# A change to a kernel

A Trainium2 kernel in Tile. Each change is traced through the code before it is run; then its result is given, and at the end why.

## The inputs

From the reference program:

~~~python
kernel_name = 'mk_decoder_preln_d4_seqx_r8_8dcc5b'
~~~

The reference program's inputs, by name, type and shape:

~~~text
x: float32 [4, 512, 128]
ctx_1024: float32 [4, 77, 128]
mask_BxS2_bk0: bool [4, 77]
L0_attn_W_attn: float32 [128, 384]
L0_attn_b_attn: float32 [384]
L0_attn_W_proj: float32 [128, 128]
L0_attn_b_proj: float32 [128]
L0_attn_temperature: float32 [1]
L0_xattn_Wk: float32 [128, 128]
L0_xattn_Wv: float32 [128, 128]
L0_xattn_bv: float32 [128]
L0_xattn_Wq: float32 [128, 128]
L0_xattn_bq: float32 [128]
L0_xattn_Wo: float32 [128, 128]
L0_xattn_bo: float32 [128]
L0_ffn_gate_w: float32 [16, 128]
L0_ffn_gate_bias: float32 [16]
L0_ffn_Wg: float32 [16, 64, 128]
L0_ffn_Wu: float32 [16, 64, 128]
L0_ffn_Wd: float32 [16, 128, 64]
L0_ffn_Ws_g: float32 [128, 128]
L0_ffn_Ws_u: float32 [128, 128]
L0_ffn_Ws_d: float32 [128, 128]
L1_attn_wq: float32 [128, 128]
L1_attn_wk: float32 [128, 128]
L1_attn_wv: float32 [128, 128]
L1_attn_wo: float32 [128, 128]
L1_attn_bo: float32 [128]
L1_xattn_w_sim: float32 [384]
L1_xattn_b_sim: float32 [1]
L1_xattn_W_qv: float32 [512, 128]
L1_xattn_b_qv: float32 [128]
L1_ffn_router_w: float32 [64, 128]
L1_ffn_e_bias: float32 [64]
L1_ffn_gate_w: float32 [64, 128, 64]
L1_ffn_up_w: float32 [64, 128, 64]
L1_ffn_down_w: float32 [64, 64, 128]
L1_ffn_sh_gate_w: float32 [128, 256]
L1_ffn_sh_up_w: float32 [128, 256]
L1_ffn_sh_down_w: float32 [256, 128]
L2_attn_W: float32 [128, 384]
L2_xattn_rms_scale: float32 [128]
L2_xattn_q_w: float32 [4, 128, 32]
L2_xattn_kv_w: float32 [2, 1, 128, 32]
L2_xattn_out_w: float32 [4, 32, 128]
L2_ffn_Wq: float32 [16, 128, 64]
L2_ffn_Wk: float32 [16, 128, 64]
L2_ffn_Wv: float32 [16, 8, 128, 64]
L2_ffn_Wo: float32 [16, 8, 64, 128]
L2_ffn_Wsel_v: float32 [16, 8, 128]
L2_ffn_Wsel_o: float32 [16, 8, 128]
L2_ffn_ln1_g: float32 [128]
L2_ffn_ln1_b: float32 [128]
L2_ffn_ln2_g: float32 [128]
L2_ffn_ln2_b: float32 [128]
L2_ffn_W1: float32 [128, 512]
L2_ffn_b1: float32 [512]
L2_ffn_W2: float32 [512, 128]
L2_ffn_b2: float32 [128]
L3_attn_Wq: float32 [128, 128]
L3_attn_Wk: float32 [128, 128]
L3_attn_Wv: float32 [128, 128]
L3_xattn_w_q: float32 [128, 1024]
L3_xattn_w_k: float32 [128, 1024]
L3_xattn_w_v: float32 [128, 1024]
L3_xattn_w_o: float32 [1024, 128]
L3_ffn_gate_w: bfloat16 [32, 128]
L3_ffn_bias: float32 [32]
L3_ffn_W1: bfloat16 [32, 128, 64]
L3_ffn_W3: bfloat16 [32, 128, 64]
L3_ffn_W2: bfloat16 [32, 64, 128]
L3_ffn_sw1: bfloat16 [64, 128]
L3_ffn_sw3: bfloat16 [64, 128]
L3_ffn_sw2: bfloat16 [128, 64]
~~~

## The kernel

This version passes the check below. Parts that the changes do not touch are left out, as marked.

~~~python
import math
from contextlib import ExitStack
import ml_dtypes
import numpy as np
import concourse.bacc as bacc
import concourse.bass as bass
import concourse.tile as tile
from concourse import bass_isa, mybir
from concourse.bass_utils import run_bass_kernel_spmd
from concourse.masks import make_identity
F32 = mybir.dt.float32
BF16 = mybir.dt.bfloat16
# ... lines 13 to 18 left out
P = 128
B, S, D = 4, 512, 128
NT = B * S // P
TB = S // P
L = 77
BIG = 1.0e30
# ... lines 25 to 27 left out
UNITS = 3
GROUPS = ((0, 1), (2, 3))
class Pack:
    def __init__(self):
        self.parts, self.at, self.n = [], {}, 0
    def add(self, name, a):
# ... lines 34 to 36 left out
        self.parts.append(a)
        self.n += a.shape[1]
    def array(self):
        out = np.zeros((P, self.n), self.parts[0].dtype)
        for (rows, at, cols), a in zip(self.at.values(), self.parts):
# ... lines 42 to 56 left out
def expert_packs(packs, stage, wg, wu, wd, sg, su, sd):
# ... lines 58 to 60 left out
    parts = -(-len(units) // UNITS)
    for k in range(parts):
        p = packs[f"{stage}.{k}"] = Pack()
        for u in range(k * len(units) // parts, (k + 1) * len(units) // parts):
# ... lines 65 to 71 left out
def in_parts(a, n):
    out = []
    for _ in range(n):
        out.append(a.astype(ml_dtypes.bfloat16))
        a = a - out[-1].astype(np.float32)
    return out
def position_rows():
# ... lines 79 to 83 left out
    for i, part in enumerate(in_parts(slopes, 3)):
        for j, at in enumerate(in_parts(pos, 2)):
            q[2 * i + j], k[2 * i + j] = part[:, None], at[None, :]
    for i, part in enumerate(in_parts(-slopes[:, None] * pos[None, :], 3)):
        q[6 + i], k[6 + i] = part, 1.0
    k[24:27] = 1.0
    return q.reshape(24, 16 * S), k.reshape(27, 4 * S)
def pack_all(inp):
# ... lines 92 to 108 left out
    one, zero = np.ones((32, S), f32), np.zeros((32, S), f32)
    p.add("cos", np.tile(np.concatenate([c, c, one]), (2, 1)))
# ... lines 111 to 128 left out
    p = packs["s1"] = Pack()
# ... lines 130 to 180 left out
    for hp in range(8):
        h = slice(2 * hp, 2 * hp + 2)
# ... lines 183 to 203 left out
    packs["l3_xattn.o"].add("o", inp["L3_xattn_w_o"].reshape(8, P, D).transpose(1, 0, 2))
    p = packs["s5"] = Pack()
    p.add("gate_bias", rep(inp["L3_ffn_bias"]))
    p = packs["s5.gate"] = Pack()
    p.add("gate", inp["L3_ffn_gate_w"].T)
    expert_packs(
        packs, "l3_ffn",
        pairs_in(inp["L3_ffn_W1"]), pairs_in(inp["L3_ffn_W3"]), pairs_out(inp["L3_ffn_W2"]),
        inp["L3_ffn_sw1"].T, inp["L3_ffn_sw3"].T, inp["L3_ffn_sw2"].T,
    )
    return packs
class Weights:
    def __init__(self, t, at):
        self.t, self.at = t, at
    def __getitem__(self, name):
        rows, at, cols = self.at[name]
        return self.t[:rows, at : at + cols]
class Net:
    SLOTS, SLOT = 4, 1280
    def __init__(self, ctx, tc, packs, dram, feed):
        self.tc, self.nc = tc, tc.nc
# ... lines 225 to 230 stand in the diff
        nc = self.nc
        pool = lambda name, bufs, **kw: ctx.enter_context(tc.tile_pool(name=name, bufs=bufs, **kw))
        self.keep = pool("keep", 1)
        self.wpool = pool("weights", self.SLOTS)
        self.small = pool("small", 4)
        self.away = pool("away", 1, space=bass.MemoryType.DRAM)
        k = self.keep
        self.x = k.tile([P, NT, D], F32, name="x")
        self.xn = k.tile([P, NT, D], F32, name="xn")
        self.xT = k.tile([P, NT * P], F32, name="xT")
        xin = dram["x"].rearrange("(t p) d -> p t d", p=P)
        fetch = lambda b: nc.sync.dma_start(self.x[:, TB * b : TB * b + TB, :], xin[:, TB * b : TB * b + TB, :])
        fetch(0)
        self.want(0)
        self.const = self.load("const", k, "const")
        self.want(1)
        for b in range(1, B):
            fetch(b)
        self.ident = k.tile([P, P], F32, name="ident")
        make_identity(nc, self.ident)
        self.ones = k.tile([P, P], F32, name="ones")
        nc.gpsimd.memset(self.ones, 1.0)
        self.identb = k.tile([P, P], BF16, name="identb")
        nc.vector.tensor_copy(self.identb, self.ident)
        self.causal = k.tile([P, P], BF16, name="causal")
        nc.gpsimd.memset(self.causal, 0.0)
        nc.gpsimd.affine_select(
            out=self.causal, in_=self.causal, pattern=[[-1, P]], compare_op=ALU.is_ge,
            fill=-BIG, base=0, channel_multiplier=1,
# ... lines 260 to 264 left out
    def banks(self, ctx, **tags):
        assert sum(tags.values()) <= 8
        self.ps = ctx.enter_context(self.tc.tile_pool(name="ps", bufs=1, space=PSUM, reuse_waits="tile"))
# ... lines 268 to 270 left out
        return self.ps.tile(list(shape), dt, tag=tag, name=tag, bufs=self.tags[tag])
# ... lines 272 to 277 left out
    def load(self, name, pool, tag, cols=None):
        at, n = self.packs[name]
        src = self.dram[name]
        t = pool.tile([P, cols or n], F32, tag=tag, name="w_" + name.replace(".", "_"))
        cast = src.dtype != F32
        (self.nc.gpsimd if cast else self.nc.sync).dma_start(t[:, :n], src)
        return Weights(t, at)
    def want(self, i):
        while len(self.loaded) <= min(i, len(self.feed) - 1):
            self.loaded.append(self.load(self.feed[len(self.loaded)], self.wpool, "w", self.SLOT))
    def pack(self, i, name):
        if name in self.stay:
            return self.stay[name]
        assert self.feed[i] == name, (self.feed[i], name)
        self.want(i)
        return self.loaded[i]
    def weave(self, dense, chain=(), every=1.0, lead=0):
        chain, due = iter(chain), -lead
        for _ in dense:
            due += 1
            while due >= every:
                next(chain, None)
                due -= every
        for _ in chain:
            pass
    def turns(self, *chains):
        chains = [iter(c) for c in chains]
        while chains:
            for c in list(chains):
                try:
# ... lines 308 to 313 stand in the diff
                if 0 <= r - lag < len(items):
                    phase(*items[r - lag])
                    yield
    def dot(self, out, *pairs):
        for i, (lhsT, rhs) in enumerate(pairs):
            self.nc.tensor.matmul(out, lhsT=lhsT, rhs=rhs, start=i == 0, stop=i == len(pairs) - 1)
    def move(self, out, in_):
        self.turn ^= 1
        if self.turn:
            self.nc.vector.tensor_copy(out, in_)
        else:
            self.nc.scalar.copy(out, in_)
    def tt(self, out, a, b, op):
        self.nc.vector.tensor_tensor(out, a, b, op)
    def tokens(self, b):
        return self.xT[:, b * S : (b + 1) * S]
    def tile_of(self, t):
        return self.xT[:, t * P : (t + 1) * P]
    def rows_of(self, a, b):
        return a[:, TB * b : TB * b + TB, :]
    def add_rows(self, b, ps):
# ... lines 335 to 343 left out
    def rsqrt(self, out, var, eps):
# ... lines 345 to 350 left out
        for _ in range(3):
# ... lines 352 to 369 left out
    def norm(self, b, rms=False):
        nc = self.nc
        mv = self.moments(lambda j: self.x[:, TB * b + j, :], TB, self.small, "ln")
        yield
        rstd = self.small.tile([P, TB], F32, tag="rstd", name="rstd")
        self.rsqrt(rstd, mv[:, :, 1], 1e-5)
        if rms:
            r, s = (self.small.tile([P, TB], F32, tag="rms", name="rms") for _ in range(2))
            self.tt(r, rstd, rstd, ALU.mult)
            self.tt(r, r, mv[:, :, 1], ALU.mult)
            self.rsqrt(s, r, 1e-6)
            self.tt(rstd, rstd, s, ALU.mult)
        yield
        nmr = self.small.tile([P, TB], F32, tag="nmr", name="nmr")
        self.scaled_rows(self.rows_of(self.xn, b), self.rows_of(self.x, b), mv, rstd, nmr)
        yield
        t = self.sm((P, TB, P))
        for j in range(TB):
            nc.tensor.transpose(t[:, j, :], self.xn[:, TB * b + j, :], self.ident)
        nc.scalar.copy(self.tokens(b), t.rearrange("p j t -> p (j t)"))
        yield
    def less_maxima(self, ps, n, pool, bufs, m=None):
        nc = self.nc
        if m is None:
# ... lines 394 to 396 left out
        self.tt(e, ps, m.unsqueeze(2).to_broadcast([P, n, L]), ALU.subtract)
        return e
    def over_sums(self, e, n, pool, bufs):
# ... lines 400 to 403 left out
        nc.gpsimd.tensor_tensor(e, e, r.unsqueeze(2).to_broadcast([P, n, L]), ALU.mult)
    def keys_first4(self, ins, pool, bufs):
        nc = self.nc
        t = self.sm((P, 4, P))
        for j, a in enumerate(ins):
# ... lines 409 to 412 left out
    def add_bias(self, b, bias):
        xs = self.rows_of(self.x, b)
        self.nc.gpsimd.tensor_tensor(xs, xs, bias.unsqueeze(1).to_broadcast([P, TB, D]), ALU.add)
    def top2(self, v, pool, tag, bufs=1):
# ... lines 417 to 422 left out
        while h > 1:
# ... lines 424 to 432 left out
    def router(self, group, W, E, pool, m):
        nc = self.nc
        n = TB * len(group)
        one = lambda shape, name: pool.tile(shape, F32, tag=name, name=name, bufs=1)
        ps = self.sm((P, n, E))
        for t in range(n):
            self.dot(ps[:, t, :], (self.tile_of(TB * group[0] + t), W["gate"]))
        m["sig"], m["sb"] = one([P, n, E], "sig"), one([P, n, E + 8], "sb")
# ... lines 441 to 443 left out
        self.tt(m["sb"][:, :, :E], m["sig"], W["gate_bias"].unsqueeze(1).to_broadcast([P, n, E]), ALU.add)
        yield
    def allowed_groups(self, sb, G, TG, pool):
# ... lines 447 to 449 left out
        one = lambda shape, name: pool.tile(shape, F32, tag=name, name=name, bufs=1)
# ... lines 451 to 453 left out
        gs = one([P, T, G], "gs")
        self.tt(gs.unsqueeze(3), hi, lo, ALU.add)
        other = gs.unsqueeze(2).to_broadcast([P, T, G, G])
        own = gs.unsqueeze(3).to_broadcast([P, T, G, G])
        gt, eq = one([P, T, G, G], "ggt"), one([P, T, G, G], "geq")
# ... lines 459 to 461 left out
        tri = self.const[f"tri{G}"].unsqueeze(1).to_broadcast([P, T, G * G])
# ... lines 463 to 465 left out
        rank = one([P, T, G], "rank")
        nc.vector.tensor_reduce(rank, gt, AX.X, ALU.add)
        yield
        nc.vector.tensor_scalar(rank, rank, float(TG), None, ALU.is_ge)
        nc.vector.tensor_scalar(rank, rank, -BIG, None, ALU.mult)
        self.tt(v, v, rank.unsqueeze(3).to_broadcast([P, T, G, n]), ALU.add)
        yield
    def topk(self, sb, E, k, pool, m):
        nc = self.nc
        T = sb.shape[1]
        one = lambda shape, name: pool.tile(shape, F32, tag=name, name=name, bufs=1)
        m8, hit = one([P, T, 8], "m8"), one([P, T, E + 8], "hit")
# ... lines 478 to 485 left out
        m["hit"] = one([P, T, E], "chosen")
        nc.vector.tensor_scalar(m["hit"], hit[:, :, :E], -PAD, None, ALU.is_equal)
    def scaled(self, w, pool, floor=None, eps=0.0, scale=1.0):
# ... lines 489 to 492 left out
        if floor is not None:
# ... lines 494 to 499 left out
        self.tt(w, w, s.unsqueeze(2).to_broadcast([P, T, E]), ALU.mult)
    def spread(self, w, group, away, pool):
# ... lines 502 to 508 left out
        for i, b in enumerate(group):
# ... lines 510 to 514 left out
            nc.sync.dma_start(away[b], wT)
# ... lines 516 to 529 left out
    def capped(self, b, W, pool, m):
        nc = self.nc
        E = 32
        one = lambda shape, name: pool.tile(shape, F32, tag=name, name=name, bufs=1)
# ... lines 534 to 536 left out
        w = m["w"] = one([P, TB, E], "wf")
# ... lines 538 to 540 left out
        before = one([P, TB, E], "before")
# ... lines 542 to 551 left out
        for t in range(TB):
            self.dot(pp[:, t, :], (self.const["upper"], hit[:, t, :]), (self.ones, before[:, t, :]))
        fits = m["fits"] = one([P, TB, E], "fits")
        nc.vector.scalar_tensor_tensor(fits, pp, float(CAP), hit, ALU.is_lt, ALU.mult)
        self.tt(w, w, fits, ALU.mult)
    def route_dense(self, b, W, pool):
# ... lines 558 to 569 left out
        for j in range(TB):
            nc.tensor.transpose(t[:, j * P : j * P + P], w3[:, j].rearrange("p k e -> p (k e)"), self.identb)
# ... lines 572 to 574 left out
    def route_slots(self, b, W, pool):
# ... lines 576 to 578 left out
        one = lambda shape, name: pool.tile(shape, F32, tag=name, name=name, bufs=1)
        own = lambda shape, dt, name: pool.tile(shape, dt, name=f"{name}{b}", bufs=1)
        yield from self.capped(b, W, pool, m)
        code = one([P, TB, E], "code")
        self.tt(code, m["place"], self.const["slot1"].unsqueeze(1).to_broadcast([P, TB, E]), ALU.add)
        self.tt(code, code, m["fits"], ALU.mult)
        yield
        m8 = one([P, TB, 8], "m8")
# ... lines 587 to 590 left out
        to, none = own([P, TB, K], I32, "to"), one([P, TB, K], "none")
# ... lines 592 to 594 left out
        for t in range(TB):
            nc.scalar.copy(sent[:, t, :, :D], self.xn[:, TB * b + t, :].unsqueeze(1).to_broadcast([P, K, D]))
# ... lines 597 to 601 left out
        same = one([P, TB, K, E], "same")
        wide = lambda a: a.unsqueeze(2).to_broadcast([P, TB, K, E])
        self.tt(same, wide(code), top.unsqueeze(3).to_broadcast([P, TB, K, E]), ALU.is_equal)
# ... lines 605 to 614 left out
    def alone(self, group, put):
        self.tc.declare_no_dep(put.ins, group=group, reason="rows of their own")
        self.tc.add_to_no_dep_group(group, put.ins)
    def empty_slots(self, pool):
        E, K, R = 32, 4, D + 2
        self.slots = self.away.tile([E * CAP, R], F32, name="slots")
        self.back = self.away.tile([3 * S * K, D], F32, name="back")
# ... lines 622 to 626 left out
        self.nc.gpsimd.tensor_copy(self.pick3, rows.unsqueeze(2).to_broadcast([3 * E, E, 64]))
# ... lines 628 to 638 left out
    def slot_experts(self, base, pool):
# ... lines 640 to 642 left out
        for i, (name, _, routed) in enumerate(self.units_of("l3_ffn", None)):
# ... lines 644 to 656 left out
        def inner(q):
            ps = self.bank("f", (P, 4, 2, H))
            xT = st.pop((q, "xT"))
            for e in range(4):
                i, name, u = units[2 * q + e // 2]
                W = self.pack(base + i, name)
# ... lines 663 to 678 left out
        def down(q):
            hT = st.pop((q, "hT"))
            y = pool.tile([P, 2, 2, D], F32, tag="made", name="made", bufs=8)
            ps = [self.bank("s", (P, 2, D)) for _ in range(2)]
            for k in range(2):
                i, name, u = units[2 * q + k]
                for half in range(2):
                    r = slice(64 * half, 64 * half + 64)
                    self.dot(ps[half][:, k, :], (hT[r, k, :], self.pack(base + i, name)["d" + u][r]))
# ... lines 688 to 702 left out
        yield from self.lagged([(q,) for q in range(8)], (inner, 1), (down, 3), (inner_turn, 2), (turn, 0))
# ... lines 704 to 710 left out
    def shared_rows(self, b, W, pool):
        nc = self.nc
        H = D // 2
        pg, pu = (self.bank("f", (P, S)) for _ in range(2))
# ... lines 715 to 720 left out
        ps = self.bank("f", (P, TB, D))
# ... lines 722 to 743 left out
    def weights_in(self, stage, E):
        if stage not in self.chunks:
            self.chunks[stage] = self.away.tile([B, E, S], F32, name=stage + "_w")
        return self.chunks[stage]
    def units_of(self, stage, group):
        names = [n for n in self.packs if n.startswith(stage + ".") and n[-1].isdigit()]
        at = []
        for n in names:
            units = [key[1:] for key in self.packs[n][0] if key[0] == "g"]
            at.append((n, [u for u in units if u[0] == "s"], [u for u in units if u[0] != "s"]))
        return at
    def ffn(self, stage, group, E, base, pool, spread=None):
# ... lines 756 to 758 left out
        away = self.chunks[stage] if not spread else None
        rest = [(b, [int(u) for u in routed]) for blk in blocks for b in group for _, _, routed in blk if routed]
        coming = []
        def chunk():
# ... lines 763 to 766 left out
            for h in range(2):
                first = h * E // 2 + units[0]
                src = away[b, first : first + len(units)].rearrange("e s -> (e s)")
# ... lines 770 to 772 left out
            coming.append(c)
# ... lines 774 to 777 left out
        at = base
        for k, blk in enumerate(blocks):
            Ws = [self.pack(at + i, n) for i, (n, _, _) in enumerate(blk)]
            at += len(blk)
            ahead = at + len(blocks[k + 1]) - 1 if k + 1 < len(blocks) else at + 1
            for b in group:
                units = [(W, u, None) for W, (_, sh, _) in zip(Ws, blk) for u in sh]
                plan = []
                for W, (_, sh, routed) in zip(Ws, blk):
                    plan += [(W, u, None) for u in sh] + [(W, u, i) for i, u in enumerate(routed)]
                acc, cs = {}, {}
                for i, (W, u, in_c) in enumerate(plan):
                    if in_c is not None and spread:
                        if u not in cs:
                            cs.update(spread([v for _, v, in_c in plan[i : i + 2] if in_c is not None]))
                        cu = cs.pop(u)
                    elif in_c is not None:
# ... lines 795 to 804 left out
                    if in_c is not None:
# ... lines 806 to 814 left out
                    self.last.append(down)
                    if len(self.last) > 2:
                        self.last.pop(0)()
                    if b == group[0] and i == 2:
                        self.want(ahead)
                    yield
    def flush(self):
        while self.last:
            self.last.pop(0)()
    def ffn_onto_x(self, stage, b):
        self.add_columns(b, self.sums.pop((stage, b)))
        yield
    def l0_attn(self, pool, W, Wo):
        nc, tc = self.nc, self.tc
        one = lambda shape, name, dt=F32: pool.tile(shape, dt, name=name, bufs=1)
        K1, K2 = 81, 99
        qs = [one([K2, 4, S], f"qs{g}", BF16) for g in range(4)]
        ks = [one([K2, 4, S], f"ks{g}", BF16) for g in range(4)]
        for g in range(4):
            nc.sync.dma_start(qs[g][72:96].rearrange("r h t -> r (h t)"), self.dram["l0_q"][:, g * 4 * S : g * 4 * S + 4 * S])
            nc.sync.dma_start(ks[g][72:99].rearrange("r h t -> r (h t)"), self.dram["l0_k"])
# ... lines 836 to 849 stand in the diff
        at = lambda i: self.ident[:48, 16 * i : 16 * i + 16]
        nc.gpsimd.tensor_tensor(rows, at(0), at(1), ALU.add)
        nc.gpsimd.tensor_tensor(rows, rows, at(2), ALU.add)
        nc.gpsimd.tensor_copy(pick, rows.unsqueeze(2).to_broadcast([48, 16, 32]))
        wp = []
        def biases():
            ps = self.mm((1, D))
            self.dot(ps, *[(Wo["bv"][:, g : g + 1], Wo["wp"][:, g * D : g * D + D]) for g in range(4)])
            br = one([1, D], "br")
            self.tt(br, ps, Wo["bp"], ALU.add)
            wp0 = one([P, D], "wp0")
            nc.vector.tensor_copy(wp0, Wo["wp"][:, :D])
            nc.sync.dma_start(wp0[8:9, :], br)
            wp.extend([wp0] + [Wo["wp"][:, g * D : g * D + D] for g in range(1, 4)])
        items = [(b, g) for b in range(B) for g in range(4)]
        made, ys, stacks = {}, {}, {}
        def project(b):
            xb = self.tokens(b)
            pq, pk = self.mm(), self.mm()
            self.dot(pq, (W["wq"], xb))
            self.dot(pk, (W["wk"], xb))
            q, k = (pool.tile([P, S], F32, tag=n, name=n, bufs=1) for n in "qk")
            nc.vector.tensor_scalar(q, pq, W["bq"], sc, ALU.add, ALU.mult)
            nc.scalar.activation(k, pk, AF.Identity, bias=W["bk"])
            yield
            q3, k5 = pool.tile([P, 3, S], BF16, tag="q3", name="q3"), pool.tile([P, 5, S], BF16, tag="k5", name="k5")
            for a, out in ((q, q3), (k, k5)):
                nc.scalar.copy(out[:, 0], a)
                self.tt(a, a, out[:, 0], ALU.subtract)
            yield
            for a, out in ((q, q3), (k, k5)):
# ... lines 881 to 894 stand in the diff
                self.dot(ps[:, j].rearrange("p h d -> p (h d)"), (self.tile_of(TB * b + j), W["wv"]))
# ... lines 896 to 915 stand in the diff
                )
                nc.vector.tensor_reduce(m[:, i, h0 : h0 + per], ps, AX.X, ALU.max, negate=True)
            return [
                lambda i=i, h0=h0, per=per: unit(i, h0, per)
                for i, per in ((3, 1), (2, 1), (1, 2), (0, 4)) for h0 in range(0, 4, per)
            ]
        def shift(b, g):
            m = made.pop((b, g, "m"))
            d3 = made[b, g, "d"] = pool.tile([P, TB, 4, 3], BF16, tag="d3", name="d3")
            rest = pool.tile([P, TB, 4], F32, tag="d_rest", name="d_rest")
            nc.vector.tensor_copy(d3[..., 0], m)
            self.tt(rest, m, d3[..., 0], ALU.subtract)
            nc.vector.tensor_copy(d3[..., 1], rest)
            self.tt(d3[..., 2], rest, d3[..., 1], ALU.subtract)
        def shift_rows(b, g):
            d3 = made.pop((b, g, "d"))
            t = self.bank("mm", [12, S], BF16)
            for i in range(TB):
                nc.tensor.transpose(t[:, i * P : i * P + P], d3[:, i].rearrange("q h p -> q (h p)"), self.identb)
            rows = pool.tile([12, S], BF16, tag="d_rows", name="d_rows", bufs=2)
            nc.scalar.copy(rows, t)
            for h in range(4):
                nc.sync.dma_start(qs[g][96:99, h, :], rows[3 * h : 3 * h + 3, :])
        def exp_units(b, g):
            es = made[b, g, "e"] = {}
            def unit(j, h0, per):
                n = S - j * P
                if h0 == 0:
                    es[j] = pool.tile([P, 4, n], F32, tag=f"e{j}", name=f"e{j}", bufs=2)
                ps = self.mm((P, per, n))
# ... lines 946 to 958 stand in the diff
            ]
        def values(b, g):
            es = made.pop((b, g, "e"))
            if g == 0:
                ys[b] = pool.tile([P, 4, S], F32, tag="y", name="y", bufs=2)
            po = self.mm()
            for j in range(TB):
                for h in range(4):
                    nc.tensor.matmul(
                        po[32 * h : 32 * h + 32, j * P :], lhsT=vs[b % 2][:, j, 4 * g + h, :], rhs=es[j][:, h, :],
                        start=j == 0, stop=j == TB - 1,
                    )
            nc.scalar.copy(ys[b][:, g, :], po)
        inv = {}
        def sums(b):
            y = ys[b]
            ps = self.mm((P, TB, 4, 4))
            for j in range(TB):
                for g in range(4):
                    self.dot(ps[:, j, g], (y[:, g, j * P : j * P + P], W["sums"]))
            den = pool.tile([P, TB, 16], F32, tag="den", name="den")
            nc.vector.reciprocal(den, ps.rearrange("p j g h -> p j (g h)"))
            inv[b] = pool.tile([P, TB, 3, 16], BF16, tag="s3", name="s3")
            self.in_three(inv[b], den, pool, "s_rest")
        def divide(b):
            y = ys[b]
            dT = self.turned3(inv.pop(b), pool)
            for g in range(4):
                c = self.mm()
                self.dot(c, (pick[:, 4 * g : 4 * g + 4].rearrange("r h i -> r (h i)"), dT))
                self.tt(y[:, g, :], y[:, g, :], c, ALU.mult)
        def close(b):
            y = ys.pop(b)
            ps = self.mm((P, TB, D))
            for j in range(TB):
                self.dot(ps[:, j, :], *[(y[:, g, j * P : j * P + P], wp[g]) for g in range(4)])
            self.add_rows(b, ps)
        def rounds(first, last):
            n = len(items)
# ... lines 998 to 1004 stand in the diff
            for r in range(first, last):
                now, prev, old, done = (item(r - i) for i in range(4))
                a = score_units(*now) if now else []
                if prev:
                    made["units", prev] = exp_units(*prev)
                late = made.pop(("units", old))[5:] if old else []
                early = made["units", prev][:5] if prev else []
                ahead = project(now[0] + 1) if now and now[1] == 1 and now[0] + 1 < B else iter(())
                for i in range(11):
                    if i == 0 and prev:
                        shift(*prev)
                    if i == 2 and prev:
                        shift_rows(*prev)
                    if i < len(a):
                        a[i]()
                    e = late[i : i + 1] if i < 6 else early[i - 6 : i - 5]
                    for unit in e:
                        unit()
                    yield
                    if i == 1 and done and done[1] == 3:
                        divide(done[0])
                        yield
                    if i == 4 and done and done[1] == 3:
                        close(done[0])
                        yield
                    if i == 7 and old:
                        values(*old)
                        yield
                    if i == 9 and old and old[1] == 3:
                        sums(old[0])
                        yield
                    if i in (1, 3, 5, 8, 10):
                        next(ahead, None)
                    if i == 7 and item(r + 2):
                        load(*item(r + 2))
        return rounds
# ... lines 1041 to 1048 left out
    def turned3(self, parts, pool):
        nc = self.nc
        n = 3 * parts.shape[3]
        t = self.bank("mm", [n, S], BF16)
        for j in range(TB):
            nc.tensor.transpose(t[:, j * P : j * P + P], parts[:, j].rearrange("p k n -> p (k n)"), self.identb)
# ... lines 1055 to 1057 left out
    def l0_context(self, pool, W):
        nc = self.nc
        kT = pool.tile([P, B * L], F32, name="kT")
        vT = pool.tile([P, B * L], F32, name="vT")
        vo = pool.tile([L, B, D], F32, name="vo")
        self.x0 = kT, vo
        ps = self.sm()
        self.dot(ps[:, : B * L], (W["Wk"], self.const["ctxT"]))
        self.move(kT, ps[:, : B * L])
        yield
        ps = self.sm()
        self.dot(ps[:, : B * L], (W["Wv"], self.const["ctxT"]))
        nc.vector.tensor_scalar(vT, ps[:, : B * L], W["bv"], None, ALU.add)
        yield
        ps = self.sm((P, B, D))
        for b in range(B):
            self.dot(ps[:L, b, :], (vT[:, b * L : b * L + L], W["Wo"]))
        self.move(vo, ps[:L])
        yield
    def l0_xattn(self, b, W, pool):
        nc = self.nc
        kT, vo = self.x0
        yield from self.norm(b)
# ... lines 1081 to 1097 left out
        ps = self.sm((P, TB, D))
# ... lines 1099 to 1102 left out
        yield from self.norm(b)
# ... lines 1104 to 1113 left out
    def l1_attn(self, b, W, pool):
# ... lines 1115 to 1117 left out
        yield from self.norm(b)
# ... lines 1119 to 1141 left out
        for j0 in range(0, TB, 2):
# ... lines 1143 to 1148 left out
            self.tt(
                y[:, j0 : j0 + 2], po[:, :, :D].rearrange("p j (h d) -> p j h d", d=8),
                den.unsqueeze(3).to_broadcast([P, 2, 16, 8]), ALU.mult,
# ... lines 1152 to 1159 left out
        ps = self.sm((P, TB, D))
# ... lines 1161 to 1164 left out
        yield from self.norm(b)
# ... lines 1166 to 1171 left out
        ps = self.sm()
# ... lines 1173 to 1176 left out
    def l1_xattn(self, b, W, pool):
# ... lines 1178 to 1181 left out
        cb = slice(b * L, b * L + L)
        s = self.sm((P, TB, L))
        nc.tensor.matmul(
            s, lhsT=self.ones[0:1, :], rhs=dw[:, cb].unsqueeze(1).to_broadcast([1, TB, L]), start=True, stop=False
# ... lines 1186 to 1210 left out
        self.dot(pc[:, 1:2], *[(self.ones, mx[:, j : j + 1]) for j in range(TB)])
# ... lines 1212 to 1219 left out
        ps = self.sm((P, TB, D))
        for j in range(TB):
            c = slice(j * P, j * P + P)
# ... lines 1223 to 1228 left out
        yield from self.norm(b)
    def l2_attn(self, b, W, pool, n):
# ... lines 1231 to 1234 left out
        yield from self.norm(b)
# ... lines 1236 to 1239 left out
        nc.scalar.mul(q, pq, 1.0 / math.sqrt(D))
# ... lines 1241 to 1259 left out
        self.tt(v, v, st[:, 2, :].unsqueeze(2).to_broadcast([P, TB, D]), ALU.mult)
        yield
        ps = self.sm((P, TB, D))
# ... lines 1263 to 1267 left out
        yield from self.norm(b, rms=True)
    def l2_context(self, W, pool, work):
        nc = self.nc
        H = 4
        one = lambda shape, name: pool.tile(shape, F32, tag=name, name=name, bufs=1)
        temp = lambda shape, name: work.tile(shape, F32, tag=name, name=name, bufs=2)
        s1 = one([P, 1], "s1")
        nc.vector.tensor_scalar(s1, W["rms"], 1.0, None, ALU.add)
        mask8 = pool.tile([1, B * L], U8, name="mask8", bufs=1)
        nc.sync.dma_start(mask8, self.dram["mask"][0:1, :])
        fill = one([1, B * L], "fill")
        for a in "q", "qr":
            nc.vector.tensor_scalar(W[a], W[a], s1, None, ALU.mult)
        yield
        nc.vector.tensor_copy(fill, mask8)
        nc.vector.tensor_scalar(fill, fill, 1.0, -FILL, ALU.subtract, ALU.mult)
# ... lines 1284 to 1286 left out
        ms, rc = one([L, B], "ms"), one([L, B], "rc")
# ... lines 1288 to 1292 left out
        self.tt(cn, ctx, rc.unsqueeze(2).to_broadcast([L, B, D]), ALU.mult)
# ... lines 1294 to 1298 left out
        nc.vector.tensor_scalar(cT, pt[:, : B * L], s1, None, ALU.mult)
# ... lines 1300 to 1302 left out
        kb, vo = one([P, B, H, L], "kb"), one([L, H, B, D], "vo")
        self.x2 = kb, vo, fill
        nc.gpsimd.memset(kb, 0.0)
        for t, w, c in ((t1, "k", "cosk"), (t2, "kr", "sink")):
            ps = self.sm()
            self.dot(ps[:, : B * L], (W[w], cT))
            self.tt(t, view(ps), W[c].unsqueeze(1).to_broadcast([P, B, L]), ALU.mult)
            yield
        for h in range(H):
            r = slice(32 * h, 32 * h + 32)
# ... lines 1313 to 1319 left out
        for h in range(H):
            r = slice(32 * h, 32 * h + 32)
# ... lines 1322 to 1326 left out
    def l2_xattn(self, b, W, pool, n):
        nc = self.nc
        H = 4
        kb, vo, fill = self.x2
# ... lines 1331 to 1339 left out
        def score(j):
            s = self.sm((P, H, L))
            self.dot(
                s,
                (q[:, j * P : j * P + P], kb[:, b]),
                (self.ones[0:1, :], fill[:, b * L : b * L + L].unsqueeze(1).to_broadcast([1, H, L])),
            )
            return self.less_maxima(s, H, pool, 2 * n)
        for j0 in range(0, TB, 2):
            es = []
            for j in (j0, j0 + 1):
                es.append(score(j))
                yield
            for e in es:
                nc.scalar.activation(e, e, AF.Exp)
            yield
            for e in es:
# ... lines 1357 to 1359 left out
            for e in es:
                eT.append(self.keys_first4([e[:, h, :] for h in range(H)], pool, 2 * n))
# ... lines 1362 to 1369 left out
        yield from self.norm(b)
    def keep_two(self, s, pool, n):
        nc = self.nc
        r = s.shape[1]
        _, lo = self.top2(s, pool, "k2", n)
# ... lines 1375 to 1377 left out
        lob = lo.to_broadcast([P, r, 8])
# ... lines 1379 to 1390 left out
        self.tt(c, c, above.to_broadcast([P, r, 8]), ALU.add)
# ... lines 1392 to 1396 left out
    def l2_gates(self, b, W, gv, away, pool, n):
# ... lines 1398 to 1408 left out
        ps = self.sm((P, TB, P))
# ... lines 1410 to 1413 left out
        nc.sync.dma_start(away[b], gT)
        yield
    def l2_ffn(self, pool, gv, y, away, passes, feed, wants):
# ... lines 1417 to 1420 left out
        nc.gpsimd.tensor_copy(pick, self.ident[:2, :2].unsqueeze(2).to_broadcast([2, 2, 64]))
# ... lines 1422 to 1424 left out
        def project(t):
# ... lines 1426 to 1431 left out
            def rope():
# ... lines 1433 to 1437 left out
                nc.scalar.mul(qk[:, 0], ps[0], 0.125)
# ... lines 1439 to 1446 left out
            def rope_rest():
                r = made[t]["r"]
                self.tt(other, other, self.const["sin"].unsqueeze(1).to_broadcast([P, 2, S]), ALU.mult)
                self.tt(r, r, other, ALU.add)
            gx = {}
            def value(j, hl):
# ... lines 1453 to 1461 left out
                self.tt(gx[j][:, hl], pv, g.unsqueeze(2).to_broadcast([P, E, 64]), ALU.mult)
# ... lines 1463 to 1469 left out
        def attend(t):
# ... lines 1471 to 1474 left out
            es = {}
            def spread(part):
                c = m["c", part] = pool.tile([P, 2, S], F32, tag="c", name="c", bufs=4)
                for hl in range(2):
                    at = (2 * hp + hl) * E + 2 * part
                    src = away[b, at : at + 2].rearrange("e s -> (e s)")
# ... lines 1481 to 1484 left out
            def score(*at):
                for i in at:
                    ss = [self.mm() for _ in range(2)]
                    for hl in range(2):
                        r = slice(64 * hl, 64 * hl + 64)
                        self.dot(ss[hl], (m["q"][r, i * P : i * P + P], m["k"][r, :]))
                    es[i] = [self.exps(ss[hl], den[:, i, hl : hl + 1], pool, 6) for hl in range(2)]
            def turn(i):
                for hl in range(2):
                    p = self.mm((P, TB, P))
                    for j in range(TB):
                        nc.tensor.transpose(p[:, j, :], es[i][hl][:, j * P : j * P + P], self.ident)
# ... lines 1497 to 1547 left out
        def rounds(first, last):
            if first == 0:
                for step in project(0):
                    step()
                    yield
            for t in range(first, last):
                if t in wants:
                    self.want(wants[t])
                yield from self.emit(attend(t) if t < n else [(lambda: None, 1)], self.merged(finish(t - 1), project(min(t + 1, n))))
        return rounds
# ... lines 1558 to 1565 left out
    def merged(self, *lists):
        at = [((i + 0.5) / len(steps), n, step) for n, steps in enumerate(lists) for i, step in enumerate(steps)]
        return [step for _, _, step in sorted(at, key=lambda a: a[:2])]
    def emit(self, main, fill):
        total, done, passed = sum(w for _, w in main), 0, 0
        for step, w in main:
# ... lines 1572 to 1574 left out
            until = len(fill) * passed // total
            for other in fill[done:until]:
# ... lines 1577 to 1579 left out
    def l2_dense(self, b, yT, W, pool, fast=False):
# ... lines 1581 to 1598 left out
        py = self.sm()
# ... lines 1600 to 1609 left out
        by.tensor_tensor(z, z, W["g2"].unsqueeze(1).to_broadcast([P, TB, D]), ALU.mult)
        by.tensor_tensor(z, z, W["c2"].unsqueeze(1).to_broadcast([P, TB, D]), ALU.add)
        yield
        self.add_rows(b, z)
        yield from self.norm(b)
# ... lines 1615 to 1622 left out
    def l3_attn(self, W, pool):
        nc = self.nc
        one = lambda shape, name: pool.tile(shape, F32, name=name)
        q, k, v = one([P, B, S], "q"), one([P, B, S], "k"), one([P, B, TB, D], "v")
        at = [0, 512, 896, 1152, 1280]
        e, m, su = one([P, B, at[-1]], "e"), one([P, at[-1]], "m"), one([P, at[-1]], "su")
        masked = one([P, P], "masked")
        nc.gpsimd.memset(masked, 1e-9)
        def project(b):
# ... lines 1632 to 1634 left out
            nc.scalar.mul(q[:, b, :], ps, 1.0 / math.sqrt(D))
# ... lines 1636 to 1650 left out
        def three():
            for j in range(TB):
                c = slice(at[j], at[j + 1])
# ... lines 1654 to 1664 left out
        def fourth():
            f = {}
            def begin(j):
                c = slice(at[j], at[j + 1])
# ... lines 1669 to 1676 left out
            def end(j):
                c = slice(at[j], at[j + 1])
# ... lines 1679 to 1687 left out
                for b in (0, 3, 1, 2):
                    p = e[:, b, at[j] : at[j] + P]
                    nc.gpsimd.affine_select(
                        out=p, in_=p, pattern=[[1, P]], compare_op=ALU.is_ge, fill=1e-9, base=0, channel_multiplier=-1,
# ... lines 1692 to 1707 left out
    def l3_context(self, pool):
        nc = self.nc
        Wk, Wv, Wo = (self.load("l3_xattn." + n, pool, "x3" + n) for n in "kvo")
        kd = self.away.tile([2, 64, 8, B, L], F32, name="x3_k")
        vd = self.away.tile([16 * L, B, D], F32, name="x3_vo")
        self.x3 = kd, vd
        yield
        for hp in range(8):
            c = slice(hp * P, hp * P + P)
# ... lines 1717 to 1720 left out
            for h in range(2):
                nc.sync.dma_start(kd[h, :, hp], k[64 * h : 64 * h + 64])
# ... lines 1723 to 1728 left out
            for h in range(2):
                po = self.bank("f", (P, B, D))
                r = slice(64 * h, 64 * h + 64)
# ... lines 1732 to 1736 left out
    def l3_keys(self, pool):
        kd, vd = self.x3
# ... lines 1739 to 1742 left out
        for h in range(2):
            self.nc.sync.dma_start(kb[64 * h : 64 * h + 64, :, :, h, :], kd[h])
# ... lines 1745 to 1747 left out
    def l3_xattn(self, base, pool):
        nc, tc = self.nc, self.tc
        HP = 8
        Wq = self.pack(base, "l3_xattn.q")
# ... lines 1752 to 1756 left out
        blocks = [[i for i, (_, r) in enumerate(rows) if (r - 1) // (2 * L) == hp] for hp in range(HP)]
        def projections(b, hp):
            c = slice(hp * P, hp * P + P)
# ... lines 1760 to 1762 left out
            nc.scalar.mul(q, pq, 0.125)
            made[b, hp, "q"] = q
        def scores(b, hp):
            q = made.pop((b, hp, "q"))
            es = []
            for j0 in range(0, TB, 2):
# ... lines 1769 to 1774 left out
                es.append(s)
            if hp == 0:
                made[b, "e"] = pool.tile([P, TB, 16, L], F32, tag="heads", name="heads", bufs=2)
            for i, s in enumerate(es):
# ... lines 1779 to 1781 left out
                wide = lambda a: a.unsqueeze(3).to_broadcast([P, 2, 2, L])
# ... lines 1783 to 1813 left out
def chained(*chains):
    for c in chains:
        yield from c
def some(steps, n):
    for _ in range(n):
        if next(steps, steps) is steps:
            return
        yield
def build(nc, packs, dram):
# ... lines 1823 to 1827 left out
    for name, part in (
        ("l0a", of("l0_ffn")), ("l0b", of("l0_ffn")), ("l1a", of("l1_ffn")), ("l1b", of("l1_ffn")),
        ("l2", f2 + f2), ("x3", ["l3_xattn.q"]), ("l3", of("l3_ffn")[:3]),
    ):
        at[name] = len(feed)
        feed += part
    with tile.TileContext(nc) as tc, ExitStack() as ctx:
        net = Net(ctx, tc, packs, dram, feed)
        both = lambda group, chain: net.turns(*[chain(b) for b in group])
        pools = {}
        def open_pool(name, right=False):
            pools[name] = ExitStack()
            return pools[name].enter_context(net.pool(name, right=right))
        close_pool = lambda name: pools.pop(name).close()
        def banks(**tags):
            if "banks" in pools:
                close_pool("banks")
            pools["banks"] = ExitStack()
            net.banks(pools["banks"], **tags)
        s1 = open_pool("s1", right=True)
        a0 = open_pool("a0")
        banks(mm=7, s=1)
        for _ in net.norm(0):
# ... lines 1851 to 1857 stand in the diff
            yield from net.route("l0_ffn", group, w1, s1)
        net.weave(rounds(7, 11), net.l0_xattn(0, w1, s1), 2.5)
        net.weave(rounds(11, 19), chained(net.l0_xattn(1, w1, s1), net.route("l0_ffn", first, w1, s1)), 2.5)
        close_pool("a0")
        ff = open_pool("ff")
        banks(f=4, acc=1, s=3)
        net.weave(net.ffn("l0_ffn", first, 16, at["l0a"], ff), chain1(second), 0.41)
        close_pool("s1")
        s2 = open_pool("s2", right=True)
        w2 = net.load("s2", s2, "w")
        def chain2(group):
            yield from both(group, lambda b: chained(net.l1_attn(b, w2, s2), net.l1_xattn(b, w2, s2)))
            yield from net.route("l1_ffn", group, w2, s2)
        x3c = open_pool("x3c")
        net.weave(
            net.turns(net.ffn("l0_ffn", second, 16, at["l0b"], ff), net.l3_context(x3c)),
            chained(net.l1_context(s2, w2), chain2(first)), 0.48, 3,
        )
        close_pool("x3c")
        net.weave(net.ffn("l1_ffn", first, 64, at["l1a"], ff), chain2(second), 0.97, 3)
        close_pool("s2")
# ... lines 1879 to 1881 left out
        away = net.away.tile([B, 128, S], F32, name="gates")
        s3 = open_pool("s3", right=True)
        w3 = net.load("s3", s3, "w")
        def chain3(b, pool, n):
            yield from net.l2_attn(b, w3, pool, n)
            yield from net.l2_xattn(b, w3, pool, n)
            yield from net.l2_gates(b, w3, gv, away, pool, n)
        work = open_pool("s3w", right=True)
        net.weave(
            net.ffn("l1_ffn", second, 64, at["l1b"], ff),
            chained(net.l2_context(w3, s3, work), both(first, lambda b: chain3(b, work, 2))), 0.48, 3,
# ... lines 1893 to 1908 left out
        rounds = net.l2_ffn(f2, gv, y, away, passes, where, wants)
        net.weave(rounds(0, 15), chained(*[chain3(b, work, 1) for b in second]), 3.3)
# ... lines 1911 to 1913 left out
        w4 = net.load("s4", s4, "w")
        dense = lambda b, fast=False: net.l2_dense(b, y[b], w4, s4, fast)
        net.weave(rounds(15, 31), chained(dense(0), dense(1)), 9, 60)
        net.weave(rounds(31, 33), dense(2), 1.3)
# ... lines 1918 to 1922 left out
        net.weave(dense(3, fast=True), chained(project(0), project(1), project(2), three()), 1.15)
        net.weave(chained(project(3), fourth()))
        net.weave(chained(*[close(b) for b in range(B)]), net.norm(0), 1, 1)
# ... lines 1926 to 1931 left out
        w5 = net.load("s5", s5, "w")
        w5.gate = net.load("s5.gate", s5, "wg")
# ... lines 1934 to 1937 left out
        def onto_x3(b):
            net.add_columns(b, net.sums.pop(("l3_xattn", b)))
            yield
            yield from net.norm(b)
        net.empty_slots(s5)
        W5 = Both()
        chain5 = lambda b: chained(onto_x3(b), net.route_slots(b, W5, s5))
        net.weave(some(steps, 40), chained(net.norm(1), net.norm(2), net.norm(3)), 3)
        net.weave(some(steps, 32), chain5(0), 1.35)
        net.want(at["l3"] + 1)
        net.weave(some(steps, 32), chain5(1), 1.35)
        net.weave(steps, chain5(2), 1.0)
# ... lines 1950 to 1955 left out
        for i, n in enumerate(of("l3_ffn")):
            net.stay[n] = net.loaded[at["l3"] + i] if i < 3 else net.load(n, ff, f"w{i}")
        chain = chained(net.norm(3), net.route_dense(3, W5, s5))
        shared = [net.shared_rows(b, net.stay[of("l3_ffn")[0]], ff) for b in range(3)]
        net.weave(chained(shared[0], shared[1], net.turns(net.slot_experts(at["l3"], ff), shared[2])), chain, 2.2)
        with tc.manual_schedule(engines={mybir.EngineType.DVE}):
            back = net.returned(range(3), ff)
            next(back)
            net.weave(net.ffn("l3_ffn", (3,), 32, at["l3"], ff, net.spread3), back, 1.5, 6)
        net.flush()
        for _ in net.out(3):
# ... lines 1967 to 1969 left out
def kernel(**inputs):
# ... lines 1971 to 1979 left out
    dram = {
        n: nc.dram_tensor(f"in_{n}".replace(".", "_"), a.shape, mybir.dt.from_np(a.dtype), kind="ExternalInput").ap()
# ... lines 1982 to 1985 left out
    r = run_bass_kernel_spmd(nc, [{f"in_{n}".replace(".", "_"): a for n, a in arrays.items()}], core_ids=[0])
    return r.results[0]["out"].reshape(B, S, D)
~~~

## The check

Each version is built for the chip and then run in the instruction-level simulator with its race detector on. The run must end, and the outputs must be finite and agree with the reference within bounds. A version can fail by a data race, a semaphore race, a deadlock, NaN or inf, wrong values, a read of memory that it has not written, or a refusal by the build. The simulator fills memory that was never written with NaN and refuses most reads of bytes that still belong to an earlier tile. Tile gives a tile its slot at its first write; tiles of one tag take their slots in the order in which the code first writes them, while other ready work may be reordered; a deadlock over slots is found when the kernel is built.

## Change 1, to the kernel above

~~~diff
--- before.py
+++ after.py
@@ -225,6 +225,7 @@
         self.packs, self.dram = packs, dram
         self.feed, self.loaded = feed, []
         self.stay = {}
+        self.first_score = None
         self.turn = 0
         self.last = []
         self.chunks, self.sums = {}, {}
@@ -308,6 +309,14 @@
                     yield next(c)
                 except StopIteration:
                     chains.remove(c)
+    def after_scores(self, chain):
+        while True:
+            with ExitStack() as order:
+                if self.first_score:
+                    order.enter_context(self.tc.issue_after(self.first_score.ins))
+                if next(chain, chain) is chain:
+                    return
+            yield
     def lagged(self, items, *phases):
         for r in range(len(items) + max(lag for _, lag in phases)):
             for phase, lag in phases:
@@ -836,14 +845,10 @@
         sc = one([P, 1], "sc")
         nc.vector.reciprocal(sc, W["temp"])
         nc.vector.tensor_scalar(sc, sc, 1.0 / math.sqrt(8), None, ALU.mult)
-        causalT = one([P, P], "causalT", BF16)
-        nc.gpsimd.memset(causalT, 0.0)
-        nc.gpsimd.affine_select(
-            out=causalT, in_=causalT, pattern=[[1, P]], compare_op=ALU.is_ge, fill=-BIG, base=0, channel_multiplier=-1,
-        )
         vs = [one([P, TB, 16, 32], f"v{i}") for i in range(2)]
         for v in vs:
-            nc.gpsimd.memset(v, 0.0)
+            flat = v.rearrange("p j h i -> p (j h i)").rearrange("p (n c) -> p n c", c=P)
+            nc.scalar.mul(flat, self.ones.unsqueeze(1).to_broadcast([P, TB * 16 * 32 // P, P]), 0.0)
             nc.gpsimd.memset(v[:, :, :, 8:9], 1.0)
         rows = one([48, 16], "own_rows")
         pick = one([48, 16, 32], "pick", BF16)
@@ -881,14 +886,20 @@
                 nc.scalar.copy(out[:, 1], a)
                 self.tt(out[:, 2], a, out[:, 1], ALU.subtract)
             yield
-            nc.gpsimd.tensor_copy(k5[:, 3:5], k5[:, 0:2])
-            qd = self.away.tile([16, 24, S], BF16, name=f"q_parts{b}")
-            kd = [self.away.tile([16, 24, S], BF16, name=f"k_parts{b}_{c}") for c in range(3)]
+            nc.vector.tensor_copy(k5[:, 3:5], k5[:, 0:2])
+            parts = ((0, 4), (4, 16)) if b == 0 else ((0, 16),)
             flat = lambda d: d.rearrange("h (d p) t -> (h d) (p t)", p=3)
-            nc.sync.dma_start(flat(qd), q3.rearrange("r p t -> r (p t)"))
-            for c in range(3):
-                nc.sync.dma_start(flat(kd[c]), k5[:, c : c + 3].rearrange("r p t -> r (p t)"))
-            stacks[b] = qd, kd
+            stacks[b] = []
+            for h0, h1 in parts:
+                r = slice(8 * h0, 8 * h1)
+                qd = self.away.tile([h1 - h0, 24, S], BF16, name=f"q_parts{b}_{h0}")
+                kd = [self.away.tile([h1 - h0, 24, S], BF16, name=f"k_parts{b}_{h0}_{c}") for c in range(3)]
+                nc.sync.dma_start(flat(qd), q3[r].rearrange("r p t -> r (p t)"))
+                for c in range(3):
+                    nc.sync.dma_start(flat(kd[c]), k5[r, c : c + 3].rearrange("r p t -> r (p t)"))
+                stacks[b].append((h0, h1, qd, kd))
+                if h0 == 0 and b == 0:
+                    load(0, 0)
             yield
             ps = self.mm((P, TB, 16, 8))
             for j in range(TB):
@@ -896,20 +907,22 @@
             nc.scalar.copy(vs[b % 2][:, :, :, :8], ps)
             yield
         def load(b, g):
-            qd, kd = stacks[b]
+            (h0, _, qd, kd), = [part for part in stacks[b] if part[0] <= 4 * g < part[1]]
+            h = slice(4 * g - h0, 4 * g - h0 + 4)
             for c in range(3):
                 r = slice(24 * c, 24 * c + 24)
-                nc.sync.dma_start(qs[g][r], qd[4 * g : 4 * g + 4].rearrange("h r t -> r h t"))
-                nc.sync.dma_start(ks[g][r], kd[c][4 * g : 4 * g + 4].rearrange("h r t -> r h t"))
+                nc.sync.dma_start(qs[g][r], qd[h].rearrange("h r t -> r h t"))
+                nc.sync.dma_start(ks[g][r], kd[c][h].rearrange("h r t -> r h t"))
         def score_units(b, g):
             m = made[b, g, "m"] = pool.tile([P, TB, 4], F32, tag="m", name="m", bufs=2)
             def unit(i, h0, per):
                 n = (i + 1) * P
                 ps = self.mm((P, per, n))
                 for h in range(per):
-                    nc.tensor.matmul(
+                    product = nc.tensor.matmul(
                         ps[:, h], lhsT=qs[g][:K1, h0 + h, i * P : n], rhs=ks[g][:K1, h0 + h, :n], start=h == 0, stop=False
                     )
+                    self.first_score = self.first_score or product
                 nc.tensor.matmul(
                     ps[:, :, i * P :], lhsT=self.identb, rhs=self.causal.unsqueeze(1).to_broadcast([P, per, P]),
                     start=False, stop=True,
@@ -946,13 +959,15 @@
                 for h in range(per):
                     nc.tensor.matmul(
                         ps[:, h], lhsT=ks[g][:, h0 + h, j * P : j * P + P], rhs=qs[g][:, h0 + h, j * P :],
-                        start=h == 0, stop=False,
+                        start=h == 0, stop=h == per - 1,
                     )
-                nc.tensor.matmul(
-                    ps[:, :, :P], lhsT=self.identb, rhs=causalT.unsqueeze(1).to_broadcast([P, per, P]),
-                    start=False, stop=True,
-                )
                 nc.scalar.activation(es[j][:, h0 : h0 + per, :], ps, AF.Exp)
+                if h0 + per == 4:
+                    d = es[j][:, :, :P]
+                    nc.gpsimd.affine_select(
+                        out=d, in_=d, pattern=[[0, 4], [1, P]], compare_op=ALU.is_ge, fill=0.0, base=0,
+                        channel_multiplier=-1,
+                    )
             return [
                 lambda j=j, h0=h0, per=per: unit(j, h0, per)
                 for j, per in ((0, 1), (1, 1), (2, 2), (3, 4)) for h0 in range(0, 4, per)
@@ -998,7 +1013,6 @@
             item = lambda i: items[i] if 0 <= i < n else None
             if first == 0:
                 yield from project(0)
-                load(0, 0)
                 biases()
                 load(0, 1)
                 yield
@@ -1851,7 +1865,8 @@
             pass
         rounds = net.l0_attn(a0, *[net.pack(i, feed[i]) for i in range(2)])
         w1 = net.load("s1", s1, "w")
-        net.weave(rounds(0, 7), chained(net.norm(1), net.norm(2), net.norm(3), net.l0_context(s1, w1)), 4)
+        chain = chained(net.norm(1), net.norm(2), net.norm(3), net.l0_context(s1, w1))
+        net.weave(rounds(0, 7), net.after_scores(chain), 4)
         net.want(at["l0a"] + 1)
         def chain1(group):
             yield from both(group, lambda b: net.l0_xattn(b, w1, s1))
~~~

### Trace

1. The hunks in order.
   - Hunk 1: new field `self.first_score = None`.
   - Hunk 2: new generator `after_scores`, which wraps a chain's steps in `issue_after(self.first_score.ins)`.
   - Hunk 3: `causalT` and its memset and select go. `vs` is zeroed by `nc.scalar.mul` of `self.ones`.
   - Hunk 4: the `k5[:, 3:5]` copy moves to VectorE. The DRAM parts of batch 0 split into heads 0-3 and 4-15, and `load(0, 0)` moves into `project(0)`.
   - Hunk 5: `load` picks a part. `score_units` records its first matmul.
   - Hunk 6: `exp_units` drops the mask matmul, so the exponential is unmasked. A GpSimd `affine_select` then zeroes the diagonal block of `es[j]`.
   - Hunk 7: the old `load(0, 0)` in `rounds` goes.
   - Hunk 8: the first chain goes through `after_scores`.

2. `after_scores`: can the added edges form a cycle? `first_score` is None until the first `score_units` unit of item (0, 0) is traced, so earlier chain steps get no edge. Later steps get an edge on TensorE to a matmul that was traced earlier.
   - That matmul needs `qs[0]`, `ks[0]` and an `mm` bank. Of these, rows 0 to 71 of `qs[0]` and `ks[0]` come from `project(0)`, whose input is `tokens(0)` from `net.norm(0)`, run to its end before the weave.
   - The chain uses the separate `s` bank for its transposes. `project(1)` needs `tokens(1)`, but it is drawn when `now[1] == 1`, after item (0, 0).
   - Every new edge points backwards, and the first score waits on no chain step that carries an edge. `with ExitStack()` closes before `yield`, so no rounds instruction is caught in the block. No cycle is found.

3. Zeroing of `vs`: `v` is [128, 4, 16, 32], which is 2048 elements per partition. `flat` is [128, 16, 128], and the broadcast of `self.ones` is [P, 2048 // 128 = 16, 128], so the shapes agree. `self.ones` was filled by `nc.gpsimd.memset(self.ones, 1.0)` in the constructor, so the product is finite zero. The following `memset(v[:, :, :, 8:9], 1.0)` overlaps it and is a tracked write after write. ScalarE reading and writing SBUF is legal.

4. Split parts, batch 0.
   - First trip: h0=0, h1=4, `r = slice(0, 32)`. `qd` is [4, 24, 512], flattened to (4·8) rows by (3·512). `q3[0:32]` gives [32, 1536]. The shapes match.
   - Second trip: h0=4, h1=16, `r = slice(32, 128)`, 96 rows against 12·8 = 96.
   - `load(0, 0)` runs after the first `append`, so the one-element unpacking finds (0, 4), and h = 0:4. `load(0, 1)` finds (4, 16), and h = 4-4 = 0:4. g=3 gives 8:12 of 12.
   - For b=1 the only part is (0, 16), and g=3 gives 12:16. Tile names differ by batch, h0 and c, so none collides.
   - `k5[:, 3:5]` is copied from 0:2 before the DMAs read `k5[r, c : c + 3]` up to index 4. The copy does not overlap itself.
   - `load` is bound in `l0_attn` before `project` first runs. This place closes.

5. Accumulation flags in `exp_units`. For j=3, per=4 and n=128, the four matmuls fill 4·128 = 512 columns of one bank. h=0 starts, h=3 stops. The Trainium skill's PSUM page says `first_mm` clears the bank's bits and a later write without it overwrites where the bit is clear, so h=1..3 land fresh in disjoint columns. For j=0, per=1, the single matmul both starts and stops. For j=2, 2·256 = 512. The sums are right without the mask matmul.

6. The new select. `es[j]` holds keys on partitions and queries from j·128 on the free axis. `d` is [128, 4, 128]; the tested value is -k + q, and q < k becomes 0.0. That is the causal condition `causalT` expressed with the same pattern and multiplier. It is emitted when `h0 + per == 4`, once per j, after all four heads: j=0 at h0=3, j=2 at h0=2, j=3 at h0=0. `values` reads `es` at i == 7, after the late units at i = 0..5. The operand is SBUF, so GpSimd may touch it. The stored result after the select is the intended zero, provided the select only replaces.

7. What reaches the exponential before the select? Previously -1e30 was added to every future key. Now the activation `nc.scalar.activation(es[j][:, h0 : h0 + per, :], ps, AF.Exp)` sees the raw score of future keys, minus a row maximum. That maximum is still taken with `self.causal` added in `score_units`, so it covers allowed keys only. Nothing bounds a future key's exponent by zero.

8. How large can it get? The position rows give `q[2 * i + j], k[2 * i + j] = part, at`, a term slope·pos of the key, and `q[6 + i], k[6 + i] = part, 1.0` built from `-slopes * pos` of the query. Together they add slope·(k − q), which is positive for a future key, assuming positive slopes.
   - The lines that define `slopes` and `pos` are left out. There are 16 heads. Slopes are split into three bf16 parts, which a pure power of two would not need. Positions take two parts, which fits integers up to 511.
   - The usual 16-head geometric slopes 2^(-(h+1)/2) fit, with a first slope of 0.7071.

9. With that slope, the farthest entry of a diagonal block has k − q = 127, giving 0.7071·127 = 89.8. Distance 126 gives 89.1, and distance 125 gives 88.4. Float32 `exp` overflows above about 88.72. The exponent also has s(q,k) minus the row's causal maximum. For q=0 of block 0 that maximum is s(0,0) alone, so the difference is of either sign.
   - Head 0 meets this in 4 batches times 4 diagonal blocks, with the three pairs of distance 126 or 127 in each. At least one entry above 88.72 is very likely. The other heads have slope at most 0.5, about 63.5, and stay finite.
   - The inf is written to `es[j]` as an intermediate result, before GpSimd reads it.

10. Does the select save it? For the final values it may, since a true select discards the inf, and `values` then multiplies zeros. The check, though, counts inf met on the way as well as in an output. The first occurrence is in the exponentials of item (0, 0), already at j=0, h=0. Whether the simulator inspects this intermediate result is not shown, and neither are the slopes, so the fault is likely rather than certain.

11. Remaining places. Moving the copy to VectorE keeps the bf16 operands in SBUF. Removing `causalT` leaves no other printed user of it. Removing the old `load(0, 0)` is covered by the one in `project(0)`, which finishes before `rounds` reaches item (0, 0).

12. Weighing. The ordering edges, the part indices, the PSUM flags and the mask direction all close. The one open fault is the unmasked exponential with a linear position bias that grows toward future keys: it reaches about 89.8 where fp32 ends at 88.72. The forecast is an inf on the way in head 0's diagonal blocks. The alternative is a pass, if only the selected values are inspected.

Verdict before the run: it produces NaN or inf (chance of passing: 36 in 100).

### Result

The version produced NaN or inf.

~~~text
NonfiniteError: dt.float32@mm_400_set:[[512, 128], [1, 512]]_acted has 3 nonfinite elements, 0.00457763671875%
~~~

## Trying a fix

Step 9 found this fault. The message's `mm_400`, 128 by 512 with suffix `acted`, fits a j=0 unit's activation input; its 3 nonfinite elements (0.00457763671875% of 65536) match the three pairs at distances 126 and 127. Masking must precede `AF.Exp`; transposing `self.causal` by matmul avoids `causalT`.

~~~diff
--- before.py
+++ after.py
@@ -960,13 +960,11 @@
                     nc.tensor.matmul(
                         ps[:, h], lhsT=ks[g][:, h0 + h, j * P : j * P + P], rhs=qs[g][:, h0 + h, j * P :],
-                        start=h == 0, stop=h == per - 1,
+                        start=h == 0, stop=False,
                     )
+                nc.tensor.matmul(
+                    ps[:, :, :P], lhsT=self.causal, rhs=self.identb.unsqueeze(1).to_broadcast([P, per, P]),
+                    start=False, stop=True,
+                )
                 nc.scalar.activation(es[j][:, h0 : h0 + per, :], ps, AF.Exp)
-                if h0 + per == 4:
-                    d = es[j][:, :, :P]
-                    nc.gpsimd.affine_select(
-                        out=d, in_=d, pattern=[[0, 4], [1, P]], compare_op=ALU.is_ge, fill=0.0, base=0,
-                        channel_multiplier=-1,
-                    )
             return [
                 lambda j=j, h0=h0, per=per: unit(j, h0, per)
~~~

`self.causal` as `lhsT` against the identity adds its transpose: -1e30 where the key follows the query, zero elsewhere. Future entries exponentiate to zero, so the select is redundant. No tile is added, the GpSimd preparation of `causalT` stays removed, and the product is finite. The early loads and `after_scores` edges remain; a later fault among them could still show, but their indices and direction close. Chance of passing: 88 in 100.

The patched version passed the check.

The pass confirms that masking before the exponential removes the nonfinite values; it does not test each hunk alone, and the patched version was not run on a chip. The patch cures the fault and gives up the dropped mask matmul and the later select. "fits a j=0 unit's activation input": j=2 and j=3 units also have 512 columns, and the overflow arises in `AF.Exp`'s result. "Masking must precede": a clamp there would also bound it. The distances rest on guessed slopes.

## Why change 1 failed

The checker refuses a nonfinite result of an activation inside the kernel, as well as one in the output. A row maximum bounds the exponent of the keys it was taken over, and of no others. Before the change the mask matmul gave future keys -1e30 ahead of `AF.Exp`, which protected them.

On a chip the damage is likely none: `fill=0.0` would overwrite the inf before `values` reads it. How that select treats inf was not run.

The trace in hindsight. Steps 7 to 9 decided it and hold as far as printed lines go: the maximum covers allowed keys only, and the bias likely passes the fp32 range. The result settles the doubt in step 10: the checker does inspect the intermediate exponentials. Steps 8 and 9 rest on left-out slope lines and a guessed geometric series. Which head, batch and block overflowed stays open: of the four block kinds the 512 columns exclude j=1, whose units have 384. The step 10 claim that item (0, 0) meets it first is therefore unconfirmed. Step 2's bank for the transposes also rests on left-out lines. The trace named no second fault, and the patched version showed none.

To carry over. When a mask moves from before an exponential to after it, bound the largest masked-out argument, with any position bias that grows toward the masked side, against the fp32 limit near 88.72. This checker objects to the intermediate inf even where a later select is meant to discard it.
